# Layer 1, last edge pair of each pass: PSUM banks for the closing partial sums and the place of the accumulation into sumT

A Trainium2 kernel in raw Bass, reviewed for correctness before it was run.

## The reference

~~~python
import numpy as np
import jax
import jax.numpy as jnp
def _softmax(x, axis=-1):
    return jax.nn.softmax(x, axis=axis)
def _gelu(x):
    return jax.nn.gelu(x, approximate=True)
def _silu(x):
    return jax.nn.silu(x)
def _sigmoid(x):
    return jax.nn.sigmoid(x)
def _layernorm(x, axis=-1, eps=1e-05):
    m = jnp.mean(x, axis=axis, keepdims=True)
    v = jnp.var(x, axis=axis, keepdims=True)
    return (x - m) / jnp.sqrt(v + eps)
def _scatter_add(tgt, idx, src, axis=0):
    return tgt.at[idx].add(src)
def _segment_sum(src, seg, n):
    return jax.ops.segment_sum(src, seg, n)
kernel_name = 'mk_gnn_resnorm_d2_gnn_r8_3ecc0a'
def setup_inputs(seed: int=0):
    np.random.seed(seed)
    _w = jnp.asarray
    def _rec_inputs():
        import jax
        import jax.numpy as jnp
        _gk = jax.random.key(seed)
        x = -0.000202 + 1 * jax.random.normal(jax.random.fold_in(_gk, 1), (6250, 128), jnp.float32)
        _s = jax.random.randint(jax.random.fold_in(_gk, 2), (100000,), 0, 6250, jnp.int32)
        _d = jax.random.randint(jax.random.fold_in(_gk, 3), (100000,), 0, 6250, jnp.int32)
        _loop = jnp.arange(6250, dtype=jnp.int32)
        src = jnp.concatenate([_s, _d, _loop])
        dst = jnp.concatenate([_d, _s, _loop])
        _o = jnp.argsort(dst, stable=True)
        src = src[_o]
        dst = dst[_o]
        edge_attr_128 = -4.21973e-05 + 0.999841 * jax.random.normal(jax.random.fold_in(_gk, 11), (206250, 128), jnp.float32)
        edge_attr_16 = 0.000196303 + 1.00016 * jax.random.normal(jax.random.fold_in(_gk, 12), (206250, 16), jnp.float32)
        edge_weight1 = jax.random.uniform(jax.random.fold_in(_gk, 14), (206250, 1), jnp.float32, 0.0, 0.999999)
        return (x, src, dst, edge_attr_128, edge_attr_16, edge_weight1)
    x, src, dst, edge_attr_128, edge_attr_16, edge_weight1 = _rec_inputs()
    def _L0_gnn_setup():
        import jax, jax.numpy as jnp
        import numpy as np
        H, C = (4, 32)
        NEG_SLOPE = 0.2
        LN_EPS = 1e-05
        N_NODES = 6250
        N_EDGES = 200000
        IN_CH = 128
        EDGE_DIM = 16
        key = jax.random.key(seed)
        ks = jax.random.split(key, 10)
        sc = 0.1
        return {'x': jax.random.normal(ks[0], (N_NODES, IN_CH), jnp.float32), 'edge_index': jax.random.randint(ks[1], (2, N_EDGES), 0, N_NODES, jnp.int32), 'edge_attr': jax.random.normal(ks[2], (N_EDGES, EDGE_DIM), jnp.float32), 'W_lin': jax.random.normal(ks[3], (H * C, IN_CH), jnp.float32) * sc, 'W_edge': jax.random.normal(ks[4], (H * C, EDGE_DIM), jnp.float32) * sc, 'att_src': jax.random.normal(ks[5], (1, H, C), jnp.float32) * sc, 'att_dst': jax.random.normal(ks[6], (1, H, C), jnp.float32) * sc, 'att_edge': jax.random.normal(ks[7], (1, H, C), jnp.float32) * sc, 'bias': jnp.zeros((H * C,), jnp.float32), 'ln_gamma': jnp.ones((H * C,), jnp.float32), 'ln_beta': jnp.zeros((H * C,), jnp.float32)}
    _L0_gnn_all = _L0_gnn_setup()
    _L0_gnn_in = {k: v for k, v in _L0_gnn_all.items() if k in ('W_lin', 'W_edge', 'att_src', 'att_dst', 'att_edge', 'bias', 'ln_gamma', 'ln_beta')}
    del _L0_gnn_all
    def _L1_gnn_setup():
        import jax, jax.numpy as jnp
        import numpy as np
        N_NODES = 6250
        N_EDGES = 75000
        HIDDEN = 128
        N_HEADS = 8
        HEAD_DIM = HIDDEN // N_HEADS
        key = jax.random.key(seed)
        ks = jax.random.split(key, 7)
        x = jax.random.normal(ks[0], (N_NODES, HIDDEN), dtype=jnp.float32)
        w_ij = jax.random.normal(ks[1], (N_EDGES, HIDDEN), dtype=jnp.float32)
        edge_index = jax.random.randint(ks[2], (2, N_EDGES), 0, N_NODES, dtype=jnp.int64)
        cutoff = jax.random.uniform(ks[3], (N_EDGES, 1), dtype=jnp.float32)
        scale = 1.0 / np.sqrt(HIDDEN)
        Wq = jax.random.normal(ks[4], (HIDDEN, HIDDEN), dtype=jnp.float32) * scale
        Wk = jax.random.normal(ks[5], (HIDDEN, HIDDEN), dtype=jnp.float32) * scale
        Wv = jax.random.normal(ks[6], (HIDDEN, HIDDEN), dtype=jnp.float32) * scale
        return {'x': x, 'w_ij': w_ij, 'edge_index': edge_index, 'cutoff': cutoff, 'Wq': Wq, 'Wk': Wk, 'Wv': Wv}
    _L1_gnn_all = _L1_gnn_setup()
    _L1_gnn_in = {k: v for k, v in _L1_gnn_all.items() if k in ('Wq', 'Wk', 'Wv')}
    del _L1_gnn_all
    return {'x': x, 'src': src, 'dst': dst, 'edge_attr_128': edge_attr_128, 'edge_attr_16': edge_attr_16, 'edge_weight1': edge_weight1, 'L0_gnn_W_lin': _L0_gnn_in['W_lin'], 'L0_gnn_W_edge': _L0_gnn_in['W_edge'], 'L0_gnn_att_src': _L0_gnn_in['att_src'], 'L0_gnn_att_dst': _L0_gnn_in['att_dst'], 'L0_gnn_att_edge': _L0_gnn_in['att_edge'], 'L0_gnn_bias': _L0_gnn_in['bias'], 'L0_gnn_ln_gamma': _L0_gnn_in['ln_gamma'], 'L0_gnn_ln_beta': _L0_gnn_in['ln_beta'], 'L1_gnn_Wq': _L1_gnn_in['Wq'], 'L1_gnn_Wk': _L1_gnn_in['Wk'], 'L1_gnn_Wv': _L1_gnn_in['Wv']}
def reference(x, src, dst, edge_attr_128, edge_attr_16, edge_weight1, L0_gnn_W_lin, L0_gnn_W_edge, L0_gnn_att_src, L0_gnn_att_dst, L0_gnn_att_edge, L0_gnn_bias, L0_gnn_ln_gamma, L0_gnn_ln_beta, L1_gnn_Wq, L1_gnn_Wk, L1_gnn_Wv):
    import jax
    import jax.numpy as jnp
    def _L0_gnn_ref(x, edge_index, edge_attr, W_lin, W_edge, att_src, att_dst, att_edge, bias, ln_gamma, ln_beta):
        import jax, jax.numpy as jnp
        import numpy as np
        H, C = (4, 32)
        NEG_SLOPE = 0.2
        LN_EPS = 1e-05
        N_NODES = 6250
        N_EDGES = 200000
        IN_CH = 128
        EDGE_DIM = 16
        N = x.shape[0]
        src, dst = (edge_index[0], edge_index[1])
        xl = (x @ W_lin.T).reshape(N, H, C)
        ef = (edge_attr @ W_edge.T).reshape(-1, H, C)
        x_j = xl[src]
        x_i = xl[dst]
        alpha = (x_i * att_src).sum(-1) + (x_j * att_dst).sum(-1) + (ef * att_edge).sum(-1)
        alpha = jax.nn.leaky_relu(alpha, NEG_SLOPE)
        amax = jax.ops.segment_max(alpha, dst, num_segments=N)
        e = jnp.exp(alpha - amax[dst])
        denom = jax.ops.segment_sum(e, dst, num_segments=N)
        alpha = e / (denom[dst] + 1e-16)
        msg = x_j * alpha[..., None]
        out = jax.ops.segment_sum(msg, dst, num_segments=N)
        out = out.reshape(N, H * C) + bias
        out = out + x
        mu = out.mean(-1, keepdims=True)
        var = ((out - mu) ** 2).mean(-1, keepdims=True)
        out = (out - mu) / jnp.sqrt(var + LN_EPS) * ln_gamma + ln_beta
        return jax.nn.elu(out)
    def _L1_gnn_ref(x, w_ij, edge_index, cutoff, Wq, Wk, Wv):
        import jax, jax.numpy as jnp
        import numpy as np
        N_NODES = 6250
        N_EDGES = 75000
        HIDDEN = 128
        N_HEADS = 8
        HEAD_DIM = HIDDEN // N_HEADS
        n = x.shape[0]
        q = (x @ Wq.T).reshape(n, N_HEADS, HEAD_DIM)
        k = (x @ Wk.T).reshape(n, N_HEADS, HEAD_DIM)
        v = (x @ Wv.T).reshape(n, N_HEADS, HEAD_DIM)
        src = edge_index[0]
        dst = edge_index[1]
        q_i = q[dst]
        k_j = k[src]
        v_j = v[src]
        w = w_ij.reshape(-1, N_HEADS, HEAD_DIM)
        alpha = jnp.sum(q_i * w * k_j, axis=-1) / jnp.sqrt(jnp.float32(HEAD_DIM))
        alpha = alpha * cutoff
        msgs = alpha[..., None] * v_j
        out = jax.ops.segment_sum(msgs, dst, num_segments=n)
        return out.reshape(n, HIDDEN)
    edge_index = jnp.stack([src, dst])
    x = _layernorm(x + _L0_gnn_ref(x, edge_index, edge_attr_16, L0_gnn_W_lin, L0_gnn_W_edge, L0_gnn_att_src, L0_gnn_att_dst, L0_gnn_att_edge, L0_gnn_bias, L0_gnn_ln_gamma, L0_gnn_ln_beta), axis=-1)
    x = _layernorm(x + _L1_gnn_ref(x, edge_attr_128, edge_index, edge_weight1, L1_gnn_Wq, L1_gnn_Wk, L1_gnn_Wv), axis=-1)
    return x
_drawn_inputs = setup_inputs
def setup_inputs(seed=0):
    import zlib
    import numpy as np
    out = dict(_drawn_inputs(seed))
    spreads = {'L0_gnn_bias': (0.0, 0.1), 'L0_gnn_ln_gamma': (1.0, 0.2), 'L0_gnn_ln_beta': (0.0, 0.1)}
    factors = {}
    for name, (base, spread) in spreads.items():
        noise = np.random.default_rng([zlib.crc32(name.encode()), seed]).standard_normal(out[name].shape)
        drawn = base * np.exp(spread * noise) if base else spread * noise
        out[name] = jnp.asarray(drawn.astype(out[name].dtype))
    for name, factor in factors.items():
        out[name] = (out[name] * factor).astype(out[name].dtype)
    return out
~~~

## The kernel before

This version passed the check below.

Parts that the change does not touch are left out, as marked.

~~~python
import numpy as np
import concourse.bass as bass
from concourse import mybir
F32 = mybir.dt.float32
BF16 = mybir.dt.bfloat16
I32 = mybir.dt.int32
ALU = mybir.AluOpType
ACT = mybir.ActivationFunctionType
AX = mybir.AxisListType
P = 128
NODES, FEAT = 6250, 128
EDGES = 206250
HEADS0, HEADS1 = 4, 8
EDGE_DIM = 16
GROUP = 8
CHUNK_GROUPS = 12
CHUNK_TILES = GROUP * CHUNK_GROUPS
RUNS = P // HEADS0
RUN = CHUNK_TILES * P // RUNS
RUN_TILES = RUN // P
TILES = -(-EDGES // P)
CHUNKS = -(-TILES // CHUNK_TILES)
# ... lines 23 to 25 left out
LAST_TILES = TILES - (CHUNKS - 1) * CHUNK_TILES
LAST_GROUPS = -(-LAST_TILES // GROUP)
NODE_BLOCKS = -(-(NODES + P) // P)
NODE_ROWS = NODE_BLOCKS * P
MROW = FEAT + HEADS0
XROW = MROW + HEADS0
PARTS = 3
WIN = 42
KWIN = PARTS * WIN
PASS_MUL, PASS_SHIFT = 25, 10
MAX_PASSES = (NODES * PASS_MUL >> PASS_SHIFT) + 1
FIN = 4
FIN_NODES = FIN * P
FIN_LAST = 3
LAST_MUL, LAST_SHIFT = 43, 14
RING_COLS = 2 * CHUNK_TILES * XROW
RAW_TILES = 28
RAW_BATCH = 4
LN_EPS = 1e-5
ROOT_MAGIC = 0x5F3759DF
SLOPE = 0.2
NEG = -1e30
# ... lines 48 to 70 left out
def program(nc, xT, xpad, src_idx0, src_tile, dst_tile, dst_row, dst_runs, base_rep, last_rep, base_row,
            ea_turned, ea, ew, w_linT, w_lin, att, w_edge, att_edge, wqkvT, rows, fin_row, ident, iota, node_of, own_tile, sel, sel_heads, fold,
            out):
    S = nc.alloc_semaphore
    def sb(name, shape, dt=F32):
        return nc.alloc_sbuf_tensor(name, shape, dt).ap()
    x_table = nc.dram_tensor("x_table", [NODE_ROWS, XROW], F32, kind="Internal").ap()
    ai_table = nc.dram_tensor("ai_table", [NODE_ROWS, PARTS, HEADS0], BF16, kind="Internal").ap()
    q_table = nc.dram_tensor("q_table", [NODE_ROWS, PARTS, FEAT], BF16, kind="Internal").ap()
    x1_table = nc.dram_tensor("x1_table", [NODE_ROWS, FEAT], F32, kind="Internal").ap()
    kv_table = nc.dram_tensor("kv_table", [NODE_ROWS, 2 * FEAT], F32, kind="Internal").ap()
# ... lines 82 to 110 left out
    psum = nc.alloc_psum_tensor("psum", [P, 8 * 512], F32).ap()
    bank = [psum[:, i * 512:(i + 1) * 512] for i in range(8)]
    wide = [psum[:, (4 + 2 * i) * 512:(6 + 2 * i) * 512] for i in range(2)]
    dst_i = ring[:, 0:TILES0].bitcast(I32)
# ... lines 115 to 134 left out
    AI = NODE_BLOCKS * HEADS0
# ... lines 136 to 154 left out
    PIECE_PAIRS = 5
    PIECES = NODE_BLOCKS // (2 * PIECE_PAIRS)
    PIECE_NODES = 2 * PIECE_PAIRS * P
    LOADS = ((0, 1), (1, 3), (3, PIECES))
# ... lines 159 to 163 left out
    def prepare_sync(sp):
        sp.dma_start(idx0[0], src_idx0[0, :, :]).then_inc(first_idx_in, 16)
        for to, of in ((w_lin_sb, w_lin), (att_sb, att), (rhs0[:, 0:FEAT], w_linT), (w_edge_sb, w_edge),
                       (att_edge_sb, att_edge), (own_tile_sb, own_tile)):
            sp.dma_start(to, of).then_inc(weights_in, 16)
        for i, (first, past) in enumerate(LOADS):
            pieces = slice(first * PIECE_NODES, past * PIECE_NODES)
# ... lines 171 to 186 left out
    def prepare_tensor(pe):
        pe.wait_ge(weights_in, 96)
        pe.matmul(bank[0][:, 0:2 * HEADS0], w_lin_sb, att_sb, start=True, stop=True)
        pe.matmul(bank[1][:, 0:HEADS0], w_edge_sb, att_edge_sb, start=True, stop=True).then_inc(folded, 1)
        pe.wait_ge(folded_sb, 1)
        def piece(i):
# ... lines 193 to 203 left out
    def prepare_scalar(act):
        for to, of in ((base_i, base_rep), (last_i, last_rep), (base_sb, base_row), (fin_sb, fin_row), (dst_i, dst_tile)):
            act.dma_start(to, of).then_inc(ints_in, 16)
        for to, of in ((ident_sb, ident), (iota_sb, iota), (sel_sb, sel), (sel_heads_sb, sel_heads), (fold_sb, fold), (node_col, node_of), (rows_sb, rows), (w_sb, wqkvT)):
            act.dma_start(to, of).then_inc(consts_in, 16)
        act.sem_inc(rows_copied, PIECE_PAIRS)
        for i in range(PIECES):
# ... lines 211 to 216 left out
    def prepare_vector(dve):
# ... lines 218 to 221 left out
        dve.wait_ge(folded, 1)
        dve.tensor_copy(rhs0[:, FEAT:W0], bank[0][:, 0:2 * HEADS0]).then_inc(folded_sb, 1)
        dve.tensor_tensor(out=we_att.rearrange("p (t h) -> p t h", h=HEADS0),
                          in0=bank[1][:, 0:HEADS0].unsqueeze(1).to_broadcast([P, GROUP, HEADS0]),
                          in1=own_tile_sb.rearrange("p (t h) -> p t h", h=HEADS0), op=ALU.mult)
        with dve.Fori(0, PIECES) as i:
# ... lines 228 to 235 left out
        for part in range(1, PARTS):
            dve.drain()
            dve.tensor_tensor(out=per_block(ai_rest if part == 1 else ai_all),
                              in0=per_block(ai_all if part == 1 else ai_rest),
                              in1=ai_parts[:, :, part - 1, :], op=ALU.subtract)
            dve.drain()
            last = dve.tensor_copy(ai_parts[:, :, part, :], per_block(ai_rest if part == 1 else ai_all))
        last.then_inc(ai_split, 1)
        dve.wait_ge(consts_in, 128)
# ... lines 245 to 277 left out
    shared = dict(
# ... lines 279 to 283 left out
        rhs0=rhs0, raw_rows=raw_rows, raw_in=raw_in, prologue_over=prologue_over, ahead=ahead, back=back, score=score,
        we_att=we_att, ring=ring, idx0=idx0, idx_all=idx_all, idx0_in=idx0_in, idx1=idx1, work=work, dst_all=dst_all, dst_pair=dst_pair, psum=psum, bank=bank, wide=wide)
    first = layer0(nc, S, sb, shared)
    second = layer1(nc, S, sb, shared)
# ... lines 288 to 313 left out
def layer0(nc, S, sb, shared):
    k = shared
    GP = GROUP * P
# ... lines 317 to 324 left out
    ROWS = CHUNK_GROUPS * HEADS0
# ... lines 326 to 345 left out
    half_neg = sb("half_neg", [P, FIN])
    y_ps, z_ps, e_ps = k["bank"][2 + 4][:, 0:FIN_NODES], k["bank"][0], k["bank"][3 + 4]
    dn_ps = e_ps[:, 0:FIN * HEADS0]
    q_ps, kv_ps = k["bank"][0], [k["bank"][4], k["bank"][5]]
    sums_copied = S("sums_copied")
    fin_turned = S("fin_turned")
# ... lines 352 to 376 left out
    score = k["score"]
    iota_pass = k["bank"][3][:, 0:WIN]
    node_at = [k["bank"][3][0:KWIN, 64 + u:65 + u] for u in range(2)]
    ex_ps = k["bank"][3][:, P:P + HEADS0 * CHUNK_TILES].rearrange("p (h t) -> p h t", h=HEADS0)
    ahead_ps = k["bank"][3][:, P:P + RUN]
    edge_change = sb("edge_change", [P, RUN + 1])
    ahead, back = k["ahead"], k["back"]
# ... lines 384 to 387 left out
    x_rows = k["ring"][:, 0:2 * CHUNK_TILES * XROW].rearrange("p (t w) -> p t w", w=XROW)
    scores_ps = k["bank"][0][:, 0:CHUNK_TILES * HEADS0]
    dst_ps = k["wide"][0][0:ROWS, :]
    dst_turned = k["bank"][1][:, 0:GROUP * ROWS]
    runs_ps = k["bank"][1][:, 0:RUN]
    small_ps = k["bank"][2]
    rows_ps = [k["wide"][1][0:WIN, u * 512:u * 512 + MROW] for u in range(2)]
    sum_ps = [k["bank"][1 + u][:, 0:WIN] for u in range(2)]
    den_ps = [k["bank"][1 + u][0:HEADS0, P:P + WIN] for u in range(2)]
    idx_in = k["idx0_in"]
    gathered = [S(f"gathered{i}") for i in range(2)]
# ... lines 399 to 411 left out
    sum_rows_copied = S("sum_rows_copied")
    summed = S("summed")
    sums_added = S("sums_added")
    scores_summed = S("scores_summed")
# ... lines 416 to 433 left out
    HALF = CHUNK_GROUPS // 2
    RAW_STEPS = RAW_TILES // RAW_BATCH
    raw_ps = k["bank"][6]
    raw_made_ps = [k["bank"][bank][:, 0:2 * MROW].rearrange("p (b w) -> p b w", b=2) for bank in (7, 2)]
    STEPS = 5
    run_ends = [ahead[:, RUN - 1:RUN], cols[:, 0:1], cols[:, 1:2]]
# ... lines 440 to 488 left out
    def on_gpsimd(pool):
        ALL = 16 * CHUNK_TILES
        RAW = 16 * RAW_TILES
        def follow(t, s):
            if t < 16:
                wait_here(pool, dve_to_pe, STEPS * s - STEPS + (2 if t == 8 else 4), pool_gate)
            elif t == 16:
                wait_here(pool, shifted, s, pool_gate)
# ... lines 497 to 504 left out
        def chunk(h, s, tiles, before, first=False):
            if not first:
                wait_here(pool, idx_in, 16 * s, pool_gate)
                wait_here(pool, rows_released, s + 1, pool_gate)
            for t in range(RAW_TILES if first else 0, tiles):
                if t >= 8 and t % 4 == 0 and not first:
                    follow(t, s)
# ... lines 512 to 518 left out
        PAIRS = CHUNKS // 2 - 1
# ... lines 520 to 534 left out
    def on_tensor(pe):
# ... lines 536 to 607 left out
        def turn_sums(c, g):
            u = g % 2
            wait_here(pe, sum_rows_copied, c + g + 1, pe_gate)
            ident = k["ident_sb"][0:WIN, 0:WIN]
            pe.transpose(sum_ps[u], sum_rows[u][:, 0:FEAT], ident)
            pe.transpose(den_ps[u], sum_rows[u][:, FEAT:MROW], ident).then_inc(summed, 1)
        def turn_slot(v, nb):
            wait_here(pe, sums_copied, v + 1, pe_gate)
# ... lines 616 to 637 left out
        def finish(last_slot=False):
            with pe.Fori(0, passes) as r:
                v = pe.snap(fin_visit)
                nb = FIN_LAST if last_slot else FIN
                turn_slot(v, nb)
                if not last_slot:
# ... lines 644 to 687 left out
    def on_scalar(act):
# ... lines 689 to 708 left out
        def copy_sums(groups):
            with act.Fori(0, passes) as r:
                c = act.snap(c_visit)
                for g in range(groups):
                    act.wait_ge(rows_summed, c + g + 1)
                    act.wait_ge(summed, c + g + 1)
                    act.activation(sum_rows[g % 2], rows_ps[g % 2], ACT.Copy).then_inc(sum_rows_copied, 1)
                act.reg_add(c_visit, c_visit, groups)
# ... lines 717 to 728 left out
        def finish_slot(s, r, last_slot):
            nb = FIN_LAST if last_slot else FIN
            nodes = nb * P
            v = act.snap(fin_visit)
# ... lines 733 to 748 left out
            if last_slot:
# ... lines 750 to 757 left out
                copy_query(v, nb)
            else:
                copy_query(v, nb)
                for half in range(2):
# ... lines 762 to 788 left out
    def on_vector(dve):
# ... lines 790 to 803 left out
        for credit, n in ((rows_released, 2), (ea_used, 2), (dst_used, 2), (scores_added, 2), (runs_used, 1),
                          (summed, 2), (x_fin_used, 1), (fin_written, 1), (q_part_copied, 1)):
            dve.sem_inc(credit, n)
        def first_pass():
# ... lines 808 to 913 left out
        def add(u, start, group):
            dve.wait_ge(summed, group + 3)
            for sums, part in ((k["sumT"], sum_ps[u]), (k["denT"], den_ps[u])):
                window = sums[:, bass.DynSlice(start, WIN)]
                last = dve.tensor_tensor(out=window, in0=window, in1=part, op=ALU.add)
# ... lines 919 to 925 left out
        def finish(s, by_pool=False):
            nb = FIN_LAST if by_pool else FIN
            nodes = nb * P
            y, z = blocks(y_ps, nb), blocks(z_ps, nb)
# ... lines 930 to 1064 left out
    dve.drain()
def layer1(nc, S, sb, shared):
    k = shared
    GP = GROUP * P
    PAIR_TILES = 2 * GROUP
    BUFS = 3
    PAIRS = GROUPS1 // 2
    CHUNK_PAIRS = CHUNK_GROUPS // 2
    TAIL_PAIRS = PAIRS - CHUNK_PAIRS * (CHUNKS - 1)
    LAST_PAIR_TILES = TILES - (PAIRS - 1) * PAIR_TILES
    LAST_TILES_OF = (GROUP, LAST_PAIR_TILES - GROUP)
    assert PAIRS * 2 == GROUPS1 and 0 < LAST_TILES_OF[1] <= GROUP and CHUNK_PAIRS % (2 * BUFS) == 0 and 2 < TAIL_PAIRS <= CHUNK_PAIRS
    cut = [0]
    def part(cols):
        cut[0] += cols
        return k["ring"][:, cut[0] - cols:cut[0]]
    tiles3 = lambda t: t.rearrange("p (t n) -> p t n", t=PAIR_TILES)
    kv = [tiles3(part(4 * GP)) for _ in range(BUFS)]
    w = [part(2 * GP) for _ in range(2)]
    q_win = [[part(FEAT // 2).bitcast(BF16)[0:KWIN, :] for _ in range(2)] for _ in range(2)]
    prod = part(2 * GP)
    message = [tiles3(part(2 * GP)) for _ in range(2)]
    iota_pass = k["bank"][1][:, 0:WIN]
    node_at = k["bank"][1][0:KWIN, 64:66]
    alpha = k["bank"][1][:, P:P + PAIR_TILES * HEADS1]
    idx = k["idx1"]
    edge_w = part(GROUPS1 * GROUP)
    blocks = lambda t, nb=FIN: t.rearrange("p (b f) -> p b f", b=FIN)[:, 0:nb, :]
    x1_fin, sT, o = (part(FIN_NODES) for _ in range(3))
    stats = part(6 * FIN).rearrange("p (b w) -> p b w", b=FIN)
    mv = part(2 * FIN).rearrange("p (b w) -> p b w", b=FIN)
    rstd, shift, newton = part(FIN), part(FIN), part(2 * FIN)
    assert cut[0] <= RING_COLS
    y_ps = k["bank"][0][:, 0:FIN_NODES]
    GW = PAIR_TILES * WIN
    onehot = [tiles3(k["work"][:, u * GW:(u + 1) * GW]) for u in range(2)]
    onehotT = k["work"][:, 2 * GW:2 * GW + GP].bitcast(BF16)[0:KWIN, :]
    assert 2 * GW + GP <= 5 * GP
    dst_pair = k["dst_pair"]
    sum_ps = [k["bank"][2 + u][:, 0:WIN] for u in range(2)]
    last_sum_ps = k["bank"][0][:, 0:WIN]
    q_ps = k["psum"][:, 4 * 512:8 * 512]
    by_group = lambda t: t.rearrange("p (u c) -> p u c", u=2)
    edge_w_in = S("edge_w_in")
    idx_in = S("idx1_in")
    x1_in = S("x1_in")
    kv_in = [S(f"kv_in{i}") for i in range(BUFS)]
    last_kv_in = [S(f"last_kv_in{u}") for u in range(2)]
    last_made = S("last_made")
    last_summed = S("last_summed")
    w_in = [S(f"w1_in{i}") for i in range(2)]
    q_in = [S(f"q_in{i}") for i in range(2)]
    dst_in = S("dst1_in")
    onehotT_made = S("onehot1T_made")
    q_spread = S("q_spread")
    q_used = S("q_used")
    msg_made = S("msg1_made")
    summed = S("summed1")
    added = S("added1")
    base_moved = S("base_moved")
    x1_used = S("x1_used")
    sums_copied = S("sums1_copied")
    fin_turned = S("fin1_turned")
    root_made = S("root1_made")
    var_made = S("var1_made")
    pool_root_made = S("pool_root1_made")
    rows_made = S("rows1_made")
    written = S("written")
    pe_gate = S("pe1_gate")
    act_gate = S("act1_gate")
    dve_gate = S("dve1_gate")
    pool_gate = S("pool1_gate")
    sp_gate = S("sp1_gate")
    MSG_CREDIT = BUFS
    def on_sync(sp):
        passes = sp.value_load(k["passes_sb"][0:1, 0:1], min_val=1, max_val=MAX_PASSES)
        due = counter(sp, "sp_due1")
        sp.reg_add(due, due, 1)
        regs = [sp.alloc_register(f"sp_base1{u}") for u in range(CHUNK_GROUPS)]
        def chunk(c, pairs):
            sp.reg_load(regs[:2 * pairs], k["base_sb"][0:1, bass.DynSlice(CHUNK_GROUPS * c, 2 * pairs)])
            for i in range(pairs):
                e = i % 2
                first_group = CHUNK_GROUPS * c + 2 * i
                turn = sp.snap(due)
                sp.wait_ge(onehotT_made, turn)
                sp.dma_start(dst_pair, k["dst_row"][0:1, bass.DynSlice(first_group * GP, 2 * GP)]
                             .to_broadcast([P, 2 * GP])).then_inc(dst_in, 16)
                sp.wait_ge(q_spread, turn)
                for u in range(2):
                    start = sp.snap(regs[2 * i + u], min_val=0, max_val=NODES)
                    sp.dma_start(q_win[e][u], k["q_table"][bass.DynSlice(start, WIN), :, :].rearrange("n s f -> (n s) f"))\
                      .then_inc(q_in[e], 16)
                sp.wait_ge(q_used, turn)
                sp.dma_start(by_group(w[e]), k["ea"][bass.DynSlice(first_group, 2), :, :].rearrange("g p n -> p g n"))\
                  .then_inc(w_in[e], 16)
# ... lines 1161 to 1170 left out
    def on_gpsimd(pool):
# ... lines 1172 to 1174 left out
        SUMS_DUE = 12
        def pair(p):
            n = pool.snap(done)
            wait_here(pool, msg_made, n + p + MSG_CREDIT - BUFS + 1, pool_gate)
            for t in range(PAIR_TILES):
                if t == SUMS_DUE:
                    wait_here(pool, summed, n + p + 2, pool_gate)
                tile = p * PAIR_TILES + t
                if tile >= TILES:
                    continue
                if tile == CHUNK_TILES:
                    pool.wait_ge(idx_in, 16)
                index = k["idx0"][1] if tile < CHUNK_TILES else idx
                pool.indirect_dma_start(kv[p % BUFS][:, t, :], None, k["kv_table"][0:NODES + WIN, :],
                                        bass.IndirectOffsetOnAxis(index[:, tile:tile + 1], 0))\
                    .then_inc(last_kv_in[t // GROUP] if p == PAIRS - 1 else kv_in[p % BUFS], 16)
        wait_here(pool, k["kv_out"], passes * (16 * CHUNKS), pool_gate)
        wait_here(pool, k["kv_last_out"], passes * 16, pool_gate)
        with pool.Fori(0, passes) as r:
            wait_here(pool, msg_made, pool.snap(done) + MSG_CREDIT, pool_gate)
            for p in range(PAIRS):
                pair(p)
            pool.reg_add(done, done, PAIRS)
            with pool.Fori(0, passes) as again:
                wait_here(pool, var_made, pool.snap(last_visit) + 1, pool_gate)
                root = rstd[:, 0:FIN_LAST]
                pool.tensor_tensor(out=root, in0=root, in1=k["half_neg"][:, 0:FIN_LAST], op=ALU.pow).then_inc(pool_root_made, 1)
                pool.reg_add(last_visit, last_visit, 1)
    def on_tensor(pe):
        passes = pe.value_load(k["passes_sb"][0:1, 0:1], min_val=1, max_val=MAX_PASSES)
        done = counter(pe, "pe_pairs1")
        fin_visit = counter(pe, "pe_fin_visit1")
        def spread(e):
            for u in range(2):
                for t in range(GROUP):
                    at = u * GP + t * P
                    last = pe.matmul(q_ps[:, at:at + P], onehotT[:, at:at + P], q_win[e][u], start=True, stop=True)
            last.then_inc(q_spread, 1)
        def sums(n, e):
            pe.wait_ge(msg_made, n + MSG_CREDIT + 1)
            for u in range(2):
                for t in range(GROUP):
                    last = pe.matmul(sum_ps[u], message[e][:, u * GROUP + t, :], onehot[e][:, u * GROUP + t, :],
                                     start=t == 0, stop=t == GROUP - 1)
            last.then_inc(summed, 1)
        def last_sums(n, e, r):
            wait_here(pe, rows_made, pe.snap(fin_visit) + 1, pe_gate)
            pe.wait_ge(last_made, r + 1)
            for u in range(2):
                if u:
                    pe.wait_ge(msg_made, n + MSG_CREDIT + 1)
                to = last_sum_ps if u == 0 else sum_ps[1]
                for t in range(LAST_TILES_OF[u]):
                    last = pe.matmul(to, message[e][:, u * GROUP + t, :], onehot[e][:, u * GROUP + t, :],
                                     start=t == 0, stop=t == LAST_TILES_OF[u] - 1)
                last.then_inc(last_summed if u == 0 else summed, 1)
        def finish(nb=FIN):
            with pe.Fori(0, passes) as r:
                v = pe.snap(fin_visit)
                wait_here(pe, rows_made, v + 1, pe_gate)
                wait_here(pe, sums_copied, v + 1, pe_gate)
                for b in range(nb):
                    last = pe.transpose(y_ps[:, b * P:(b + 1) * P], sT[:, b * P:(b + 1) * P], k["ident_sb"])
                last.then_inc(fin_turned, 1)
                pe.reg_add(fin_visit, fin_visit, 1)
        def chunk(pairs, slot_due, last_chunk=False, r=None):
            n = pe.snap(done)
            for i in range(pairs):
                if not last_chunk or i + 1 < pairs:
                    pe.wait_ge(q_used, n + i + 3)
                    spread((i + 1) % 2)
                if slot_due and i == 0:
                    finish()
                if last_chunk and i + 1 == pairs:
                    last_sums(n + i, i % 2, r)
                else:
                    sums(n + i, i % 2)
            pe.reg_add(done, done, pairs)
        with pe.Fori(0, passes) as r:
            wait_here(pe, onehotT_made, pe.snap(done) + 2, pe_gate)
            spread(0)
            chunk(CHUNK_PAIRS, False)
            with pe.Fori(1, CHUNKS - 1) as c:
                chunk(CHUNK_PAIRS, True)
            chunk(TAIL_PAIRS, True, True, r)
            finish(FIN_LAST)
    def on_scalar(act):
        act.dma_start(edge_w, k["ew"]).then_inc(edge_w_in, 16)
        passes = act.value_load(k["passes_sb"][0:1, 0:1], min_val=1, max_val=MAX_PASSES)
        done = counter(act, "act_pairs1")
        fin_visit = counter(act, "act_fin_visit1")
        fin_reg = act.alloc_register("act_fin1")
        for credit, n in ((x1_used, 1), (fin_turned, 1), (rows_made, 1), (written, 16)):
            act.sem_inc(credit, n)
        def finish(s, due, nb=FIN):
            with act.Fori(0, passes) as r:
# ... lines 1271 to 1274 left out
                act.dma_start(blocks(x1_fin, nb), rows_of(k["x1_table"])).then_inc(x1_in, 16)
                wait_here(act, added, act.snap(done) + due, act_gate)
                act.wait_ge(fin_turned, v + 1)
                act.activation(sT[:, 0:nb * P], k["sumT"][:, bass.DynSlice(start, nb * P)], ACT.Copy).then_inc(sums_copied, 1)
# ... lines 1279 to 1293 left out
    def on_vector(dve):
# ... lines 1295 to 1302 left out
        regs = [dve.alloc_register(f"dve_base1{u}") for u in range(CHUNK_GROUPS)]
        held = [dve.alloc_register(f"dve_base_before1{u}") for u in range(2)]
        for credit, n in ((onehotT_made, 1), (q_spread, 2), (q_used, 2), (msg_made, MSG_CREDIT), (summed, 3), (base_moved, 1)):
            dve.sem_inc(credit, n)
        dve.memset(k["sumT"], 0.0)
# ... lines 1308 to 1319 left out
            dve.wait_ge(q_in[e], 32 * (uses + 1))
            dve.tensor_tensor(out=by_group(onehotT), in0=by_group(dst_pair)[0:KWIN, :, :],
                              in1=node_at.unsqueeze(2).to_broadcast([KWIN, 2, GP]), op=ALU.is_equal).then_inc(onehotT_made, 1)
        def make_onehot(e, group):
            dve.tensor_tensor(out=onehot[e], in0=iota_pass.unsqueeze(1).to_broadcast([P, PAIR_TILES, WIN]),
                              in1=k["drel"][:, bass.DynSlice(group * GROUP, PAIR_TILES)].unsqueeze(2)
                              .to_broadcast([P, PAIR_TILES, WIN]), op=ALU.is_equal)
        def add(sums_of, reg):
            window = k["sumT"][:, bass.DynSlice(dve.snap(reg, min_val=0, max_val=NODES), WIN)]
            return dve.tensor_tensor(out=window, in0=window, in1=sums_of, op=ALU.add)
        def last_pair(e, buf, group, uses, turn, r, sums_of):
            for u in range(2):
                n = LAST_TILES_OF[u]
                tiles = slice(u * GROUP, u * GROUP + n)
                cols = slice(u * GP, u * GP + n * P)
                heads = slice(u * GROUP * HEADS1, (u * GROUP + n) * HEADS1)
                by_tile = alpha[:, heads].rearrange("p (t h) -> p t h", h=HEADS1)
                dve.wait_ge(last_kv_in[u], 16 * n * (r + 1))
                if u == 0:
                    dve.wait_ge(q_spread, turn)
                dve.tensor_tensor(out=tiles3(q_ps)[:, tiles, :], in0=tiles3(q_ps)[:, tiles, :], in1=kv[buf][:, tiles, 0:FEAT], op=ALU.mult)
                dve.drain()
                if u == 0:
                    dve.wait_ge(w_in[e], 16 * (uses + 1))
                    dve.tensor_tensor(out=prod[:, cols], in0=q_ps[:, cols], in1=w[e][:, cols], op=ALU.mult)
                else:
                    dve.tensor_tensor(out=prod[:, cols], in0=q_ps[:, cols], in1=w[e][:, cols], op=ALU.mult).then_inc(q_used, 1)
                dve.drain()
                dve.tensor_reduce(out=alpha[:, heads], in_=prod[:, cols].rearrange("p (t d) -> p t d", d=FEAT // HEADS1), axis=AX.X, op=ALU.add)
                dve.drain()
                dve.scalar_tensor_tensor(
                    out=by_tile, in0=by_tile, scalar=(FEAT // HEADS1) ** -0.5,
                    in1=edge_w[:, bass.DynSlice((group + u) * GROUP, n)].unsqueeze(2).to_broadcast([P, n, HEADS1]),
                    op0=ALU.mult, op1=ALU.mult)
                dve.drain()
                dve.tensor_tensor(
                    out=message[e][:, tiles, :].rearrange("p t (h d) -> p t h d", h=HEADS1),
                    in0=kv[buf][:, tiles, FEAT:].rearrange("p t (h d) -> p t h d", h=HEADS1),
                    in1=by_tile.unsqueeze(3).to_broadcast([P, n, HEADS1, FEAT // HEADS1]),
                    op=ALU.mult).then_inc(last_made if u == 0 else msg_made, 1)
                if u == 0:
                    dve.wait_ge(summed, turn)
                    add(sum_ps[0], sums_of[0])
                    dve.drain()
                    add(sum_ps[1], sums_of[1]).then_inc(added, 1)
            dve.reg_add(due, due, 1)
        def finish(last_slot=False):
            nb = FIN_LAST if last_slot else FIN
            nodes = nb * P
            with dve.Fori(0, passes) as r:
                v = dve.snap(fin_visit)
                v_last = dve.snap(last_visit)
                wait_here(dve, x1_in, 16 * (v + 1), dve_gate)
                wait_here(dve, fin_turned, v + 2, dve_gate)
                dve.tensor_tensor(out=y_ps[:, 0:nodes], in0=y_ps[:, 0:nodes], in1=x1_fin[:, 0:nodes], op=ALU.add)\
                   .then_inc(x1_used, 1)
                dve.drain()
                spread(dve, blocks(y_ps, nb), stats, mv, nb)
                if last_slot:
                    dve.tensor_scalar(rstd[:, 0:nb], mv[:, 0:nb, 1], LN_EPS, None, ALU.add).then_inc(var_made, 1)
                    wait_here(dve, pool_root_made, v_last + 1, dve_gate)
                    dve.reg_add(last_visit, last_visit, 1)
                else:
                    inverse_root(dve, rstd, mv[:, :, 1], newton)
                dve.scalar_tensor_tensor(out=shift[:, 0:nb], in0=mv[:, 0:nb, 0], scalar=-1.0, in1=rstd[:, 0:nb], op0=ALU.mult, op1=ALU.mult)\
                   .then_inc(root_made, 1)
                dve.reg_add(fin_visit, fin_visit, 1)
        def chunk(c, pairs, r, first_chunk=False, last_chunk=False):
            dve.reg_load(regs[:2 * pairs], k["base_sb"][0:1, bass.DynSlice(CHUNK_GROUPS * c, 2 * pairs)])
            long_uses, short_uses = (dve.snap(reg) for reg in kv_uses)
            even_odd = [dve.snap(reg) for reg in w_uses]
            for i in range(pairs):
                e, buf = i % 2, i % BUFS
                group = CHUNK_GROUPS * c + 2 * i
                sums_of = held if i == 0 else regs[2 * i - 2:2 * i]
                adding = not (first_chunk and i == 0)
                turn = dve.snap(due)
                if last_chunk and i == pairs - 1:
                    last_pair(e, buf, group, even_odd[e] + i // 2, turn, r, sums_of)
                    continue
                dve.wait_ge(kv_in[buf], 16 * PAIR_TILES * ((long_uses if buf == 0 else short_uses) + i // BUFS + 1))
                dve.wait_ge(q_spread, turn)
                dve.tensor_tensor(out=tiles3(q_ps), in0=tiles3(q_ps), in1=kv[buf][:, :, 0:FEAT], op=ALU.mult)
                if adding:
                    dve.wait_ge(summed, turn)
                    add(sum_ps[0], sums_of[0])
                dve.drain()
                dve.wait_ge(w_in[e], 16 * (even_odd[e] + i // 2 + 1))
                dve.tensor_tensor(out=prod, in0=q_ps, in1=w[e], op=ALU.mult).then_inc(q_used, 1)
                if adding:
                    add(sum_ps[1], sums_of[1]).then_inc(added, 1)
                dve.drain()
                dve.tensor_reduce(out=alpha, in_=prod.rearrange("p (t d) -> p t d", d=FEAT // HEADS1), axis=AX.X, op=ALU.add)
                if not last_chunk or i + 2 < pairs:
                    make_node_at(group + 4)
                dve.drain()
                by_tile = alpha.rearrange("p (t h) -> p t h", h=HEADS1)
                dve.scalar_tensor_tensor(
                    out=by_tile, in0=by_tile, scalar=(FEAT // HEADS1) ** -0.5,
                    in1=edge_w[:, bass.DynSlice(group * GROUP, PAIR_TILES)].unsqueeze(2).to_broadcast([P, PAIR_TILES, HEADS1]),
                    op0=ALU.mult, op1=ALU.mult)
                if not last_chunk or i + 1 < pairs:
                    make_onehot(1 - e, group + 2)
                dve.drain()
                dve.tensor_tensor(
                    out=message[e].rearrange("p t (h d) -> p t h d", h=HEADS1),
                    in0=kv[buf][:, :, FEAT:].rearrange("p t (h d) -> p t h d", h=HEADS1),
                    in1=by_tile.unsqueeze(3).to_broadcast([P, PAIR_TILES, HEADS1, FEAT // HEADS1]),
                    op=ALU.mult).then_inc(msg_made, 1)
                dve.reg_add(due, due, 1)
                if not last_chunk or i + 2 < pairs:
                    make_onehotT(e, even_odd[e] + i // 2 + 1, dve.snap(due))
                if i == 0 and not first_chunk:
                    finish()
            for u in range(2):
                dve.reg_mov(held[u], regs[2 * pairs - 2 + u])
            dve.reg_add(kv_uses[0], kv_uses[0], -(-pairs // BUFS))
            dve.reg_add(kv_uses[1], kv_uses[1], pairs // BUFS)
            for e in range(2):
                dve.reg_add(w_uses[e], w_uses[e], (pairs + 1 - e) // 2)
        with dve.Fori(0, passes) as r:
            before = [dve.snap(reg) for reg in w_uses]
            make_node_at(0)
            make_onehot(0, 0)
            dve.drain()
            make_onehotT(0, before[0], None)
            dve.drain()
            make_node_at(2)
            dve.drain()
            make_onehotT(1, before[1], dve.snap(due))
            chunk(0, CHUNK_PAIRS, r, first_chunk=True)
            with dve.Fori(1, CHUNKS - 1) as c:
                chunk(c, CHUNK_PAIRS, r)
            chunk(CHUNKS - 1, TAIL_PAIRS, r, last_chunk=True)
            dve.wait_ge(last_summed, r + 1)
            add(last_sum_ps, held[0])
            dve.drain()
            dve.wait_ge(summed, dve.snap(due))
            add(sum_ps[1], held[1]).then_inc(added, 1)
            finish(True)
            dve.drain()
            for numbers in (k["node_pass"], iota_pass):
                dve.tensor_scalar(numbers, numbers, float(WIN), None, ALU.add)
            dve.tensor_scalar(k["base_sb"], k["base_sb"], WIN, NODES, ALU.add, ALU.min).then_inc(base_moved, 1)
            dve.drain()
    return on_sync, on_gpsimd, on_tensor, on_scalar, on_vector
def kernel(x, src, dst, edge_attr_128, edge_attr_16, edge_weight1, L0_gnn_W_lin, L0_gnn_W_edge,
           L0_gnn_att_src, L0_gnn_att_dst, L0_gnn_att_edge, L0_gnn_bias, L0_gnn_ln_gamma, L0_gnn_ln_beta,
           L1_gnn_Wq, L1_gnn_Wk, L1_gnn_Wv):
    import concourse.bacc as bacc
    from concourse.bass_utils import run_bass_kernel_spmd
    f32, i32 = np.float32, np.int32
    x = np.asarray(x)
    src, dst = np.asarray(src).astype(i32), np.asarray(dst).astype(i32)
    slots = TILES0 * P
    turned = lambda v: v.reshape(CHUNKS, CHUNK_TILES, P).transpose(0, 2, 1)
    src_p = np.concatenate([src, np.zeros(slots - EDGES, i32)])
    dst_p = np.concatenate([dst, np.full(slots - EDGES, NODES, i32)])
    slots1 = GROUPS1 * GROUP * P
    ea = np.concatenate([np.asarray(edge_attr_128), np.zeros((slots1 - EDGES, FEAT), f32)])
    ea16 = np.concatenate([np.asarray(edge_attr_16), np.zeros((slots - EDGES, EDGE_DIM), f32)])
    ew = np.concatenate([np.asarray(edge_weight1)[:, 0], np.zeros(slots1 - EDGES, f32)])
    xpad = np.concatenate([x, np.zeros((NODE_ROWS - NODES, FEAT), f32)])
    per_chunk = dst_p.reshape(CHUNKS, RUNS, RUN)
    around = np.concatenate([np.array([-1], i32), dst_p, np.array([-1], i32)])
    runs = np.stack([around[n * RUN:n * RUN + RUN + 2] for n in range(CHUNKS * RUNS)])
    dst_runs = np.tile(runs.reshape(CHUNKS, 1, RUNS, RUN + 2), (1, HEADS0, 1, 1)).reshape(CHUNKS, P, RUN + 2)
    group_ends = dst_p.reshape(GROUPS0, GROUP * P)
    def by_head(vector):
        v = np.asarray(vector).reshape(HEADS0, -1)
        m = np.zeros((HEADS0, v.shape[1], HEADS0), f32)
        for h in range(HEADS0):
            m[h, :, h] = v[h]
        return m.reshape(-1, HEADS0)
    sel4 = np.zeros((P, HEADS0), f32)
    sel4[np.arange(HEADS0) * RUNS, np.arange(HEADS0)] = 1
    arrays = {
        "xT": xpad.T, "xpad": xpad,
        "src_idx0": np.concatenate([turned(src_p), turned(src_p)[:1]]),
# ... lines 1499 to 1509 left out
        "w_edge": np.tile(np.asarray(L0_gnn_W_edge), (1, GROUP)), "att_edge": by_head(L0_gnn_att_edge),
# ... lines 1511 to 1518 left out
        "sel": np.tile(sel4, (1, FEAT // HEADS0)),
# ... lines 1520 to 1524 left out
    args = {name: nc.dram_tensor(f"{name}_dram", list(a.shape), mybir.dt.from_np(a.dtype), kind="ExternalInput").ap()
            for name, a in arrays.items()}
    args["out"] = nc.dram_tensor("out_dram", [NODE_ROWS, FEAT], F32, kind="ExternalOutput").ap()
# ... lines 1528 to 1531 left out
~~~

## The change

The last pair of a layer 1 pass is processed in two halves so that the tensor engine can start on the first half early. The change gives the second half its own PSUM space in bank 4, which the query product no longer needs by then, instead of reusing `sum_ps[1]`. With banks 2 and 3 left untouched, the vector engine can postpone adding the previous pair's sums until both halves of the message are made. This shortens the path to the last matmuls, and the deferred adds overlap with them.

~~~diff
--- before.py
+++ after.py
@@ -1101,9 +1101,9 @@
     onehotT = k["work"][:, 2 * GW:2 * GW + GP].bitcast(BF16)[0:KWIN, :]
     assert 2 * GW + GP <= 5 * GP
     dst_pair = k["dst_pair"]
     sum_ps = [k["bank"][2 + u][:, 0:WIN] for u in range(2)]
-    last_sum_ps = k["bank"][0][:, 0:WIN]
+    last_sum_ps = [k["bank"][bank][:, 0:WIN] for bank in (0, 4)]
     q_ps = k["psum"][:, 4 * 512:8 * 512]
     by_group = lambda t: t.rearrange("p (u c) -> p u c", u=2)
     edge_w_in = S("edge_w_in")
     idx_in = S("idx1_in")
@@ -1222,9 +1222,9 @@
             pe.wait_ge(last_made, r + 1)
             for u in range(2):
                 if u:
                     pe.wait_ge(msg_made, n + MSG_CREDIT + 1)
-                to = last_sum_ps if u == 0 else sum_ps[1]
+                to = last_sum_ps[u]
                 for t in range(LAST_TILES_OF[u]):
                     last = pe.matmul(to, message[e][:, u * GROUP + t, :], onehot[e][:, u * GROUP + t, :],
                                      start=t == 0, stop=t == LAST_TILES_OF[u] - 1)
                 last.then_inc(last_summed if u == 0 else summed, 1)
@@ -1356,13 +1356,12 @@
                     out=message[e][:, tiles, :].rearrange("p t (h d) -> p t h d", h=HEADS1),
                     in0=kv[buf][:, tiles, FEAT:].rearrange("p t (h d) -> p t h d", h=HEADS1),
                     in1=by_tile.unsqueeze(3).to_broadcast([P, n, HEADS1, FEAT // HEADS1]),
                     op=ALU.mult).then_inc(last_made if u == 0 else msg_made, 1)
-                if u == 0:
-                    dve.wait_ge(summed, turn)
-                    add(sum_ps[0], sums_of[0])
-                    dve.drain()
-                    add(sum_ps[1], sums_of[1]).then_inc(added, 1)
+            dve.wait_ge(summed, turn)
+            add(sum_ps[0], sums_of[0])
+            dve.drain()
+            add(sum_ps[1], sums_of[1]).then_inc(added, 1)
             dve.reg_add(due, due, 1)
         def finish(last_slot=False):
             nb = FIN_LAST if last_slot else FIN
             nodes = nb * P
@@ -1451,12 +1450,12 @@
             with dve.Fori(1, CHUNKS - 1) as c:
                 chunk(c, CHUNK_PAIRS, r)
             chunk(CHUNKS - 1, TAIL_PAIRS, r, last_chunk=True)
             dve.wait_ge(last_summed, r + 1)
-            add(last_sum_ps, held[0])
+            add(last_sum_ps[0], held[0])
             dve.drain()
             dve.wait_ge(summed, dve.snap(due))
-            add(sum_ps[1], held[1]).then_inc(added, 1)
+            add(last_sum_ps[1], held[1]).then_inc(added, 1)
             finish(True)
             dve.drain()
             for numbers in (k["node_pass"], iota_pass):
                 dve.tensor_scalar(numbers, numbers, float(WIN), None, ALU.add)
~~~

## The check

The check is the build for the chip, then a run in the instruction-level simulator with its race detector on. The run must end, and the outputs must be finite and agree with the reference within bounds. The ways it can end:

A. it passes
B. a data race: two accesses to the same memory (SBUF, PSUM or DRAM) that nothing orders, a PSUM bank conflict among them
C. a semaphore race: a wait that different increments can meet, or an increment or clear that is not ordered with a wait and can change what the wait sees
D. deadlock or hang: instructions wait on each other for ever, whether the build finds the cycle, the simulator stops, or the run times out
E. NaN or inf turns up in an output or on the way
F. wrong values: finite, but they differ from the reference by more than the check allows
G. a read of memory that was never written or still holds another tile's data, or an access out of bounds
H. the build refuses the kernel: no space, an operand or instruction that the hardware rules do not allow, or a check of the builder such as low-precision accumulation
I. the chip stops the program with an error

## The review, before the run

Sizes: TILES = 1612, CHUNKS = 17, PAIRS = 101, TAIL_PAIRS = 5 and LAST_TILES_OF = (8, 4). The last pair holds groups 200 and 201. The pair before it holds groups 198 and 199.

**Bank 4 as the new target.** `q_ps` covers banks 4 to 7, and half 0 of the last pair uses banks 4 and 5.
- The tensor engine writes bank 4 only after `pe.wait_ge(msg_made, n + MSG_CREDIT + 1)`. The vector engine raises that on the half 1 message, several drains after its last access to bank 4. Safe.
- The next writer is `spread(0)` of the next pass, behind `onehotT_made >= done + 2`. One pass gives 2 + 96 + 3 = 101 increments on a credit of 1, so the value is 102 against a wait for 103. Only the next pass's first `make_onehotT` supplies it, and that follows `add(last_sum_ps[1], held[1])` and drains. Safe.
- `start=t == 0` opens the group, so stale bits do not matter.

**Banks 2 and 3.** The last pair no longer writes them. Their next writer is pair 0 of the next pass, after a later `msg_made`. The delayed reads are safe.

**Bank 0.** The `rows_made` wait before it and the `sums_copied` wait after it are unchanged.

**Bank conflicts.** While the tensor engine writes bank 4, the vector engine reads banks 2 and 3, then bank 0 after `last_summed`. It reads bank 4 only after the final `summed` wait. Safe.

**Counts.** `turn` is n + 3 and `summed` starts at 3, so `wait_ge(summed, turn)` asks for sums 0 to n-1. The last sums may already have raised it further, which is harmless. `added` still rises 101 times per pass. The tensor engine's last sums need only `rows_made`, `last_made` and `msg_made`, none of which depends on the moved adds. No cycle.

**Order among the vector engine's own updates of `sumT`.** This place deserves the least trust. Each `add` reads and writes a 42-column window of `sumT`. Everywhere else shown, two successive adds have a `dve.drain()` between them.

Before the change, `add(sum_ps[1], sums_of[1])` was followed by half 1 with its four drains, and only then by the first held add. Now the sequence is:
- `add(sum_ps[1], sums_of[1]).then_inc(added, 1)`
- `dve.reg_add(due, due, 1)`, then register moves and adds
- `dve.wait_ge(last_summed, r + 1)`
- `add(last_sum_ps[0], held[0])`

No drain is left between the two adds. Register operations run on the sequencer and do not wait for the datapath. The `last_summed` wait does not help either. The tensor engine raises it after `last_made`, which the vector engine issued on half 0, before the moved add. It can be satisfied while that add is still in flight. The vector engine never waits on `added`.

The windows do overlap. Edges are sorted by destination with about 33 per node, so a 1024-edge group spans about 31 nodes. Group 199 starts near node 6175 and its window ends near 6217. Group 200 starts near 6206. About 11 columns at the tail of the first write are read and rewritten by the second add. The Trainium skill page on VectorE states that a same-engine read-after-write with no semaphore between is unsafe, and it measured exactly the tail of the previous output as stale. The race detector should report this pair on the first pass.

**Other checks.** The half 1 message write and the following add touch different memory. The held adds keep their own drain. Shapes, dtypes and addition order are unchanged, so numerics, NaN and build rules give no concern.

Chances: A 8%, B 86%, C 1%, D 1%, E 0.5%, F 2%, G 0.5%, H 0.5%, I 0.5%.

Forecast: B

## The result

The version failed with a data race.

~~~text
RaceCondition: Single-core race (core 0)
READ(sumT) without proper synchronization with prior op WRITE(sumT) which is DVE instruction #4251, but this READ is only synchronized with DVE instructions through #4250.
Prior Instruction I-13058 : DVE TensorTensor out=[dt.float32@sumT_set:R[DVE_tmp_13061][[6400, 128], [1, 42]]] in=[dt.float32@sumT_set:R[DVE_tmp_13061][[6400, 128], [1, 42]], dt.float32@psum_set+1536:[[4096, 128], [1, 42]]] op=AluOpType.add  update:S[added1]++1
Current Instruction I-13073 : DVE TensorTensor out=[dt.float32@sumT_set:R[DVE_tmp_13076][[6400, 128], [1, 42]]] in=[dt.float32@sumT_set:R[DVE_tmp_13076][[6400, 128], [1, 42]], dt.float32@psum_set:[[4096, 128], [1, 42]]] op=AluOpType.add 
~~~

## The repair

A later version passed the same check. Against the failing version:

~~~diff
--- before.py
+++ after.py
@@ -1444,18 +1444,19 @@
             make_onehotT(0, before[0], None)
             dve.drain()
             make_node_at(2)
             dve.drain()
             make_onehotT(1, before[1], dve.snap(due))
             chunk(0, CHUNK_PAIRS, r, first_chunk=True)
             with dve.Fori(1, CHUNKS - 1) as c:
                 chunk(c, CHUNK_PAIRS, r)
             chunk(CHUNKS - 1, TAIL_PAIRS, r, last_chunk=True)
+            dve.drain()
             dve.wait_ge(last_summed, r + 1)
             add(last_sum_ps[0], held[0])
             dve.drain()
             dve.wait_ge(summed, dve.snap(due))
             add(last_sum_ps[1], held[1]).then_inc(added, 1)
             finish(True)
             dve.drain()
             for numbers in (k["node_pass"], iota_pass):
                 dve.tensor_scalar(numbers, numbers, float(WIN), None, ALU.add)
~~~

## Why

**The fault.** Two accumulations into `sumT` now follow each other on the vector engine with nothing that waits for the first to finish. The lines, in code order, are:

- `add(sum_ps[1], sums_of[1]).then_inc(added, 1)`, now the last engine instruction of `last_pair`;
- `dve.reg_add(due, due, 1)`, then the `reg_mov` and `reg_add` lines at the end of `chunk`;
- `dve.wait_ge(last_summed, r + 1)`;
- `add(last_sum_ps[0], held[0])`.

Each `add` uses one window of `sumT` as both `in0` and `out`.

**Matching the message.** A partition row of `psum` is 4096 elements and a bank is 512, so `psum_set+1536` is bank 3, which is `sum_ps[1]`. With `update:S[added1]++1`, that fits two call sites: the ordinary one in `chunk` and the one in `last_pair`. The ordinary one is followed at once by `dve.drain()`, which leaves `last_pair`. The current instruction reads `psum_set` at offset 0, which is bank 0. In layer 1 the only accumulation into `sumT` that reads there is `add(last_sum_ps[0], held[0])`.

The tool says the read is ordered after vector instructions through #4250, while the write is #4251. That fits the code: the last `dve.drain()` stands directly in front of the writing add, and no later line extends the ordering past it.

**Why the wait does not help.** The tensor engine raises `last_summed` after the first half's matmuls. They depend on `last_made`, which the vector engine raises on the first half's message, before the moved add. The semaphore therefore carries no news of that add. The add does increment `added`, but no wait on `added` stands between the two adds.

**Why the earlier version was clean.** There the same two adds from banks 2 and 3 into `sumT` stood inside `if u == 0:`. The second half followed with four drains before control reached `add(last_sum_ps, held[0])`. Those drains ordered the accumulations as a side effect. Moving the adds below the loop took them out of that cover.

**The repair.** One `dve.drain()` is inserted after `chunk(CHUNKS - 1, TAIL_PAIRS, r, last_chunk=True)` and before the `last_summed` wait. It holds the vector engine until the bank 3 add has completed, so the held add reads finished `sumT` columns. This cures the fault: it orders the two accesses rather than hiding them, and it is the same device that separates the other successive adds. The repaired version passed the check.

**What the repair keeps.** The repair leaves bank 4 for the second half, the two-entry `last_sum_ps`, the changed target in `last_sums` and the moved adds themselves. None of them had to be undone.

**Not settled.** The message gives windows with register offsets, so it does not show which columns overlapped, nor whether the detector compared exact columns. It does not name the pass. The check stopped at the race, so whether `sumT` would have held wrong numbers in that run is unknown.

## On a chip

It could do harm: the Trainium skill page on VectorE reports, from measurement on trn2, that a vector instruction reading what the previous one wrote, with no semaphore between, saw the tail of that output stale. By the estimate in the review the two windows overlap at the tail of the first, so the held add could drop contributions of the preceding group there. No chip run of this kernel is shown, and if the `last_summed` wait happens to last long enough the stale read would not appear.

## The review in hindsight

The review was right about the letter, the pair of instructions and the missing drain. The deciding step was to compare what stood between `add(sum_ps[1], sums_of[1])` and the held add before and after the move: four drains before, only register work and one wait after. It then asked whether that wait covers the add, and traced `last_summed` back through `last_made` to a point before the add.

One link rests on less than the rest. The overlap of about 11 columns was worked out from mean edges per node, with window starts assumed to be each group's first node. The contents of `base_sb` are not printed. The message neither confirms that number nor the words "on the first pass".

## What to carry to other kernels

When an accumulation is moved later on the same engine, list what stood between it and the next access to its destination, because drains that belonged to other work may have been ordering the two. Program order and register work on one vector queue do not order a read after a write. A semaphore wait does so only if its increment cannot come before the write has completed, so trace each wait back to the instruction it vouches for.
